# A change to a kernel

A Trainium2 kernel in Tile for eight cores. Each change is traced through the code before it is run; then its result is given, and at the end why.

## The inputs

From the reference program:

~~~python
kernel_name = 'mk_decoder_postln_d1_seqx_r8_07e46f'
~~~

The reference program's inputs, by name, type and shape, before any split over the cores:

~~~text
x: bfloat16 [4, 256, 256]
ctx_1024: bfloat16 [4, 256, 128]
L0_attn_w_qkv: bfloat16 [6144, 256]
L0_attn_w_o: bfloat16 [256, 2048]
L0_xattn_Wq: bfloat16 [128, 128]
L0_xattn_bq: bfloat16 [128]
L0_xattn_Wk: bfloat16 [128, 128]
L0_xattn_bk: bfloat16 [128]
L0_ffn_weight: bfloat16 [256, 256]
L0_ffn_gate_w: bfloat16 [8, 256]
L0_ffn_A_w: bfloat16 [8, 16, 256]
L0_ffn_B_w: bfloat16 [8, 256, 16]
~~~

## The kernel

This version passes the check below.

~~~python
import functools
import numpy as np
import ml_dtypes
import concourse.bass as bass
from concourse import mybir
from concourse.masks import make_identity
from concourse.libnrt import (
    PhysicalAddress,
    get_dma_mask_from_physical,
    logical_to_physical_core_id,
    TRN2_NUM_CORES_PER_NODE,
)
from concourse.kernels.custom_comms.operand import DstId, remote_transfer
BF = mybir.dt.bfloat16
F = mybir.dt.float32
AF = mybir.ActivationFunctionType
ALU = mybir.AluOpType
AX = mybir.AxisListType
NODE = TRN2_NUM_CORES_PER_NODE
EPS = 1e-5
NEG = -1e30
HEADS = 4
CHIP = [list(range(8))]
@functools.cache
def phys_of(node_id):
    return [logical_to_physical_core_id(lg, node_id, trn_type="TRN2") for lg in range(NODE)]
def pick(mask, n, taken=0):
    free = [e for e in range(16) if (mask & ~taken) >> e & 1][:n]
    assert len(free) == n, (hex(mask), hex(taken), n)
    return sum(1 << e for e in free)
def input_shard_spec():
    return {
        "x": ("core_a", None, None),
        "ctx_1024": (("core_a", "core_b"), None, None),
        "L0_attn_w_o": (None, ("core_b", "hbm")),
    }
def rope_tables():
    inv = (1.0 / 10000.0 ** (np.arange(0, 128, 2, dtype=np.float32) / 128)).astype(np.float32)
    ang = np.arange(256, dtype=np.float32)[None, :] * np.concatenate([inv, inv])[:, None]
    return np.concatenate([np.cos(ang), np.sin(ang)], axis=1).astype(ml_dtypes.bfloat16)
def mask_tables():
    i = np.arange(128)[:, None]
    c = np.arange(128)[None, :]
    ok0 = (c <= i) & (c > i - 64)
    ok1 = ok0 | ((i < 64) & (c > 64 + i))
    z = np.float32(0.0)
    return np.concatenate([np.where(o, z, np.float32(NEG)) for o in (ok0, ok1)], axis=1).astype(ml_dtypes.bfloat16)
ORDER_A = """
XT0 XT1 eXT0:D eXT1:D Tq0 Tk0 eTq0:D eTk0:A Tq1 Pq01 eTq1:A Pq00 eq01:D Tk1 eq00:A Pk00 eTk1:D Pk01 mq00:D
ek00:A Pq11 mq01:D ek01:A CT rq01:D Pq10 rq00:P eCT:A mk00:D Tv eq11:A mk01:D CP eq10:A eTv:D Pk11 rk01:P
eCP:A Pk10 rk00:D ek11:A mq11:D CE mq10:P ek10:A M0 cmax M1 S0 mk10:D cexp mk11:D V1 N0 V0 rk10:P eV1:A V3
rq10:D E0a N1 M2 rq11:P V2 eV0:A rk11:D cnorm E0b M3 FI S1 E1a eV3:D n0:P eV2:A TW N2 E1b MIX FF N3 E2a CM
n1:P eTW:D TP0 E2b eFF:D E3a TP1 n2:P eTP0:D eTP1:D O0 E3b n3a:D O1 LO eO0:A TP2 n3b:D TP3a eO1:A Y0 eTP2:D
eCM:A eTP3a:D TP3b O2 eTP3b:D O3a eO2:A O3b Y1 eO3b:D eO3a:A Y2 eLO Y3 FS B0 yp0:D yp1:A
"""
ORDER_B = """
eFS:A eB0:A B1 B2 eB1:D eB2:A
"""
def kernel(tc, ins, outs):
    nc = tc.nc
    PE, ACT, DVE, POOL, SP = nc.tensor, nc.scalar, nc.vector, nc.gpsimd, nc.sync
    w = ins["L0_attn_w_qkv"]
    x = ins["x"][:, :, :].flatten_outer_dims()
    wo = ins["L0_attn_w_o"][:, :]
    ctx = ins["ctx_1024"][:, :, :].flatten_outer_dims()
    out = outs[0][:, :, :].flatten_outer_dims()
    with (
        tc.tile_pool(name="sb", bufs=1) as sb,
        tc.tile_pool(name="ps", bufs=1, space=bass.MemoryType.PSUM) as ps,
    ):
        def tp(name="tp"):
            return ps.tile([128, 1024], BF, name=name, tag="tp", bufs=2)
        def mm(name="mm"):
            return ps.tile([128, 512], F, name=name, tag="mm", bufs=6)
        def S(name, shape, dt=BF):
            return sb.tile(shape, dt, name=name)
        def warm(n=1):
            acc = mm("warm")
            for _ in range(n):
                PE.matmul(acc[:], hot[:, 0:128], hot[:], start=True, stop=True)
        one = S("one", [1, 256])
        DVE.memset(one[:], 1.0)
        hot = S("hot", [128, 512])
        DVE.memset(hot[:], 0.0)
        rope = S("rope", [128, 2, 256])
        xn = S("xn", [128, 4, 256])
        wn = S("wn", [128, 12, 256])
        ctxn = S("ctxn", [128, 2, 128])
        mask = S("mask", [128, 256])
        won = S("won", [128, 2, 512])
        fwn = S("fwn", [128, 2, 256])
        an = S("an", [128, 256])
        gn = S("gn", [8, 256])
        bn = S("bn", [128, 2, 8, 16])
        xo = S("xo", [128, 256])
        wqk = S("wqk", [128, 2, 128])
        bqk = S("bqk", [1, 256])
        def load_w(eng, j, i, t, n):
            eng.dma_start(
                wn[:, 4 * i + t : 4 * i + t + n, :],
                w[bass.ds(j * 512 + 2048 * i + 128 * t, 128 * n), :].rearrange("(t p) d -> p t d", p=128),
            )
        with tc.manual_schedule(engines={mybir.EngineType.SP, mybir.EngineType.Activation, mybir.EngineType.Pool}):
            SP.dma_start(xn[:], x.rearrange("(t p) d -> p t d", p=128))
            SP.dma_start(ctxn[:], ctx.rearrange("(t p) d -> p t d", p=128))
            ja = ACT.partition_id() % 4
            js = SP.partition_id() % 4
            load_w(ACT, ja, 0, 0, 2)
            load_w(ACT, ja, 1, 0, 2)
            load_w(ACT, ja, 1, 2, 2)
            ACT.preload_act_table_set("natural_log_exp_and_others")
            load_w(SP, js, 0, 2, 2)
            SP.dma_start(rope[:], nc.inline_tensor(rope_tables(), name="rope_tab")[:, :].rearrange("p (a n) -> p a n", a=2))
            load_w(SP, js, 2, 0, 4)
            SP.dma_start(mask[:], nc.inline_tensor(mask_tables(), name="mask_tab")[:, :])
            SP.dma_start(won[:], wo.rearrange("(t p) i -> p t i", p=128))
            SP.dma_start(fwn[:], ins["L0_ffn_weight"][:, :].rearrange("(t p) h -> p t h", p=128))
            SP.dma_start(an[:], ins["L0_ffn_A_w"][:, :, :].flatten_outer_dims())
            SP.dma_start(gn[:], ins["L0_ffn_gate_w"][:, :])
            for t in range(2):
                SP.dma_start(bn[:, t], ins["L0_ffn_B_w"][:, t * 128 : t * 128 + 128, :].rearrange("e p r -> p e r"))
            SP.dma_start(xo[:], x[bass.ds(js * 128, 128), :])
            idn = S("idn", [128, 128])
            make_identity(nc, idn[:])
            POOL.dma_start(wqk[:, 0, :], ins["L0_xattn_Wq"][:, :])
            POOL.dma_start(wqk[:, 1, :], ins["L0_xattn_Wk"][:, :])
            POOL.dma_start(bqk[:, 0:128], ins["L0_xattn_bq"][:].rearrange("(o p) -> o p", o=1))
            POOL.dma_start(bqk[:, 128:256], ins["L0_xattn_bk"][:].rearrange("(o p) -> o p", o=1))
            cen = S("cen", [128, 2, 2, 256])
            C = cen[:, 0]
            IC = cen[:, 1]
            DVE.memset(cen[:, 0], -1.0 / 256)
            DVE.memset(cen[:, 1], -2.0 / 256)
            for a in range(2):
                for t in range(2):
                    DVE.tensor_scalar(cen[:, a, t, t * 128 : t * 128 + 128], idn[:], -(a + 1.0) / 256, None, ALU.add)
            bigU = S("bigU", [128, 2, 512])
            every = S("every", [128, 8, 256])
            POOL.tensor_scalar(bigU[:, :, 256:512], C, EPS**0.5, None, ALU.mult)
            POOL.memset(every[:], 0.0)
        xT = S("xT", [128, 2, 512])
        wT = S("wT", [128, 3, 2, 512])
        qk = S("qk", [128, 2, 2, 2, 512])
        tt1 = S("tt1", [128, 2, 2, 2, 1024])
        qr = S("qr", [128, 2, 2, 2, 512])
        v = S("v", [128, 4, 512])
        vm = S("vm", [128, 2, 512])
        woT = S("woT", [128, HEADS, 256])
        yp = S("yp", [128, 4, 2, 128])
        zr = S("zr", [128, 4, 2, 128])
        fin = S("fin", [128, 256])
        oT = S("oT", [128, HEADS, 512])
        nmax = S("nmax", [128, 4, 4], F)
        ssum = S("ssum", [128, 4, 4], F)
        srec = S("srec", [128, 4, 4], F)
        pe_ = S("pexp", [128, 4, 4, 128])
        pn = S("pnrm", [128, 4, 4, 128])
        pT = S("pT", [128, 4, 4, 128])
        ps_of = {}
        copy_on = {"A": ACT.copy, "D": DVE.tensor_copy}
        eng_of = {"D": DVE, "P": POOL}
        def pe_xt(k):
            pt = ps_of["XT", k] = tp()
            for t in range(4):
                PE.transpose(pt[:, t * 128 : t * 128 + 128], xn[:, t, k * 128 : k * 128 + 128], idn[:])
        def ev_xt(e, k):
            copy_on[e](xT[:, k, :], ps_of["XT", k][:, 0:512])
        def pe_tw(i, hp):
            pt = ps_of["T", i, hp] = tp()
            for k in range(2):
                for t in range(2):
                    dst = pt[:, k * 256 : k * 256 + 256].rearrange("p (a h f) -> p h a f", h=2, a=2)[:, t]
                    PE.transpose(dst, wn[:, 4 * i + 2 * hp + t, k * 128 : k * 128 + 128], idn[:])
        def ev_tw(e, i, hp):
            copy_on[e](wT[:, i, :, hp * 256 : hp * 256 + 256], ps_of["T", i, hp][:, 0:512].rearrange("p (k n) -> p k n", k=2))
        def pe_tv():
            pt = ps_of["Tv"] = tp()
            for k in range(2):
                for t in range(4):
                    o = (k * 4 + t) * 128
                    PE.transpose(pt[:, o : o + 128], wn[:, 8 + t, k * 128 : k * 128 + 128], idn[:])
        def ev_tv(e):
            copy_on[e](wT[:, 2].rearrange("p k n -> p (k n)"), ps_of["Tv"][:])
        def pe_proj(i, hp, a):
            acc = ps_of["P", i, hp, a] = mm()
            for k in range(2):
                o = hp * 256 + a * 128
                PE.matmul(acc[:], wT[:, i, k, o : o + 128], xT[:, k, :], start=k == 0, stop=k == 1)
        def ev_proj(e, i, hp, a):
            acc, dst, sc = ps_of["P", i, hp, a], qk[:, i, hp, a, :], 128.0**-0.5 if i == 0 else 1.0
            if e == "A":
                ACT.activation(dst, acc[:], AF.Copy, scale=sc)
            else:
                DVE.tensor_scalar(dst, acc[:], sc, None, ALU.mult)
        def rope_mul(e, i, hp, s):
            src = qk[:, i, hp].rearrange("p a (b n) -> p (a b) n", b=2)
            dst = tt1[:, i, hp].rearrange("p s (g n) -> p s g n", n=256)
            eng_of[e].tensor_tensor(dst[:, s], src, rope[:, s : s + 1, :].broadcast_to([128, 4, 256]), ALU.mult)
        def rope_add(e, i, hp, a):
            t = tt1[:, i, hp].rearrange("p s (a n) -> p s a n", a=2)
            eng_of[e].tensor_tensor(qr[:, i, hp, a], t[:, 0, a], t[:, 1, 1 - a], ALU.add if a else ALU.subtract)
        def pe_v(t):
            acc = ps_of["V", t] = mm()
            for k in range(2):
                PE.matmul(acc[:], xT[:, k, t * 128 : t * 128 + 128], wT[:, 2, k, :], start=k == 0, stop=k == 1)
        def ev_v(e, t):
            copy_on[e](v[:, t, :], ps_of["V", t][:])
        def mix_v():
            vv = v[:].rearrange("p (b t) n -> p b t n", t=2)
            SP.dma_start(vm[64:128], vv[64:128, :, 0, :])
            SP.dma_start(vm[0:64], vv[0:64, :, 1, :])
        def pe_wo():
            pt = ps_of["TW"] = tp()
            for h in range(HEADS):
                for t in range(2):
                    PE.transpose(pt[:, h * 256 + t * 128 : h * 256 + t * 128 + 128], won[:, t, h * 128 : h * 128 + 128], idn[:])
        def ev_wo(e):
            copy_on[e](woT[:].rearrange("p h n -> p (h n)"), ps_of["TW"][:])
        ctxT = S("ctxT", [128, 512])
        cq = S("cq", [128, 2, 256])
        cmax = S("cmax", [128, 2], F)
        csum = S("csum", [128, 2], F)
        crec = S("crec", [128, 2], F)
        cexp = S("cexp", [128, 2, 256])
        catt = S("catt", [128, 2, 256])
        mT = S("mT", [128, 2, 256])
        ffn = S("ffn", [128, 2, 392])
        lb = S("lb", [128, 256])
        bigF = S("bigF", [128, 2, 392])
        def pe_ctx():
            pt = ps_of["CT"] = tp()
            for t in range(2):
                PE.transpose(pt[:, t * 128 : t * 128 + 128], ctxn[:, t, :], idn[:])
                PE.transpose(pt[:, 256 + t * 128 : 256 + t * 128 + 128], wqk[:, t, :], idn[:])
        def ev_ctx(e):
            copy_on[e](ctxT[:], ps_of["CT"][:, 0:512])
        def pe_cq():
            acc = ps_of["CP"] = mm()
            for t in range(2):
                dst = acc[:, t * 256 : t * 256 + 256]
                PE.matmul(dst, ctxT[:, 256 + t * 128 : 384 + t * 128], ctxT[:, 0:256], start=True, stop=False)
                PE.matmul(dst, bqk[:, t * 128 : t * 128 + 128], one[:], start=False, stop=True)
        def ev_cq(e):
            copy_on[e](cq[:].rearrange("p t n -> p (t n)"), ps_of["CP"][:])
        def pe_energy():
            acc = ps_of["CE"] = mm()
            for t in range(2):
                PE.matmul(acc[:, t * 256 : t * 256 + 256], cq[:, 0, t * 128 : t * 128 + 128], cq[:, 1, :], start=True, stop=True)
        def ctx_max():
            DVE.tensor_reduce(cmax[:], ps_of["CE"][:].rearrange("p (t n) -> p t n", t=2), AX.X, ALU.max, negate=True)
        def ctx_exp():
            for t in range(2):
                ACT.activation(
                    cexp[:, t, :], ps_of["CE"][:, t * 256 : t * 256 + 256], AF.Exp, bias=cmax[:, t : t + 1], accum_out=csum[:, t : t + 1]
                )
        def ctx_norm():
            DVE.reciprocal(crec[:], csum[:])
            for t in range(2):
                DVE.scalar_tensor_tensor(catt[:, t, :], cexp[:, t, :], crec[:, t : t + 1], IC[:, t, :], ALU.mult, ALU.add)
        def pe_map():
            acc = ps_of["CM"] = mm()
            for o in range(2):
                for t in range(2):
                    PE.matmul(acc[:, o * 256 : o * 256 + 256], C[:, t, o * 128 : o * 128 + 128], catt[:, t, :], start=t == 0, stop=t == 1)
        def ev_map(e):
            copy_on[e](mT[:].rearrange("p t n -> p (t n)"), ps_of["CM"][:])
        def pe_ffn():
            acc = ps_of["FF"] = mm()
            for o in range(2):
                dst = acc[:, o * 256 : o * 256 + 256]
                for t in range(2):
                    PE.matmul(dst, fwn[:, t, o * 128 : o * 128 + 128], C[:, t, :], start=t == 0, stop=t == 1)
        def add_identity():
            for t in range(2):
                blk = fwn[:, t, t * 128 : t * 128 + 128]
                POOL.tensor_tensor(blk, blk, idn[:], ALU.add)
        def ev_ffn(e):
            copy_on[e](ffn[:, :, 136:392], ps_of["FF"][:].rearrange("p (t n) -> p t n", t=2))
        def pe_ag():
            pt = ps_of["FS"] = tp()
            for o in range(2):
                PE.transpose(pt[:, o * 136 : o * 136 + 128], an[:, o * 128 : o * 128 + 128], idn[:])
                PE.transpose(pt[:, o * 136 + 128 : o * 136 + 136], gn[:, o * 128 : o * 128 + 128], idn[0:8, 0:8])
        def ev_ag(e):
            copy_on[e](ffn[:, :, 0:136], ps_of["FS"][:, 0:272].rearrange("p (t n) -> p t n", t=2))
        def pe_lora():
            acc = ps_of["LO"] = mm()
            for t in range(2):
                PE.matmul(acc[:, 0:256], bn[:, t].rearrange("p e r -> p (e r)"), C[:, t, :], start=t == 0, stop=t == 1)
        def ev_lora():
            ACT.activation(lb[:], ps_of["LO"][:, 0:256], AF.Copy, scale=16.0)
        def pe_big(n):
            acc = ps_of["B", n] = mm()
            if n == 0:
                for o in range(2):
                    for t in range(2):
                        PE.matmul(acc[:, o * 256 : o * 256 + 256], mT[:, t, o * 128 : o * 128 + 128], C[:, t, :], start=t == 0, stop=t == 1)
            else:
                o = n - 1
                for t in range(2):
                    PE.matmul(acc[:, 0:392], mT[:, t, o * 128 : o * 128 + 128], ffn[:, t, :], start=t == 0, stop=t == 1)
        def ev_big(e, n):
            if n == 0:
                copy_on[e](bigU[:, :, 0:256], ps_of["B", 0][:].rearrange("p (t n) -> p t n", t=2))
            else:
                copy_on[e](bigF[:, n - 1, :], ps_of["B", n][:, 0:392])
        def pe_mask(h):
            ps_of["S", h] = mm("S")
            m2 = mask[:].rearrange("p (o n) -> p o n", o=1).broadcast_to([128, 2, 256])
            PE.matmul(ps_of["S", h][:], idn[:], m2, start=True, stop=False, skip_group_check=True)
        def pe_scores(hp):
            g = dict(start=False, stop=True, skip_group_check=True)
            for o, qa, qn, ka, kn, c in ((0, 0, 128, 0, 128, 0), (0, 128, 128, 128, 64, 128), (0, 128, 64, 64, 64, 192), (64, 192, 64, 192, 64, 192)):
                for b in range(2):
                    for a in range(2):
                        for hl in range(2):
                            P = slice(hl * 64, hl * 64 + 64)
                            q = qr[P, 0, hp, a, b * 256 + qa : b * 256 + qa + qn]
                            kk = qr[P, 1, hp, a, b * 256 + ka : b * 256 + ka + kn]
                            PE.matmul(ps_of["S", 2 * hp + hl][o : o + qn, b * 256 + c : b * 256 + c + kn], q, kk, **g)
        def row_max(h):
            DVE.tensor_reduce(nmax[:, h], ps_of["S", h][:].rearrange("p (t n) -> p t n", t=4), AX.X, ALU.max, negate=True)
        def exps(h, ts):
            for t in ts:
                ACT.activation(
                    pe_[:, h, t, :],
                    ps_of["S", h][:, t * 128 : t * 128 + 128],
                    AF.Exp,
                    bias=nmax[:, h, t : t + 1],
                    accum_out=ssum[:, h, t : t + 1],
                )
        def normalize(e, h, ts):
            n = slice(ts[0], ts[-1] + 1)
            DVE.reciprocal(srec[:, h, n], ssum[:, h, n])
            if e == "P":
                POOL.tensor_tensor(
                    pn[:, h], pe_[:, h], srec[:, h].rearrange("p (t o) -> p t o", o=1).broadcast_to([128, 4, 128]), ALU.mult
                )
            else:
                for t in ts:
                    DVE.tensor_scalar(pn[:, h, t, :], pe_[:, h, t, :], srec[:, h, t : t + 1], None, ALU.mult)
        def pe_pt(h, ts):
            pt = ps_of["TP", h, ts[0]] = tp("pT")
            for t in ts:
                PE.transpose(pt[:, t * 128 : t * 128 + 128], pn[:, h, t, :], idn[:])
        def ev_pt(e, h, ts):
            n = slice(ts[0] * 128, ts[-1] * 128 + 128)
            copy_on[e](pT[:, h].rearrange("p t n -> p (t n)")[:, n], ps_of["TP", h, ts[0]][:, n])
        def pe_o(h, bs):
            acc = ps_of["O", h, bs[0]] = mm("O")
            hs = slice(h * 128, h * 128 + 128)
            for b in bs:
                o0 = b * 256
                pa, pb = pT[:, h, 2 * b, :], pT[:, h, 2 * b + 1, :]
                va, vb = v[:, 2 * b, hs], v[:, 2 * b + 1, hs]
                PE.matmul(acc[:, o0 : o0 + 128], va, pa, start=True, stop=True)
                PE.matmul(acc[:, o0 + 128 : o0 + 192], vm[:, b, hs], pb[:, 0:64], start=True, stop=True)
                PE.matmul(acc[:, o0 + 192 : o0 + 256], vb, pb[:, 64:128], start=True, stop=True)
        def ev_o(e, h, bs):
            n = slice(bs[0] * 256, bs[-1] * 256 + 256)
            copy_on[e](oT[:, h, n], ps_of["O", h, bs[0]][:, n])
        def pe_y(h):
            for t in range(2):
                if h == 0:
                    ps_of["Y", t] = mm("Y")
                PE.matmul(ps_of["Y", t][:], woT[:, h, t * 128 : t * 128 + 128], oT[:, h, :], start=h == 0, stop=h == HEADS - 1)
        def ev_y(e, t):
            copy_on[e](yp[:, :, t, :], ps_of["Y", t][:].rearrange("p (c n) -> p c n", c=4))
        def send_y(cc, sem):
            for arm in tc.SwitchCoreId([mybir.EngineType.Pool], n=4 * NODE):
                lg, psrc = arm.logical % NODE, arm.pa.phys
                tab = phys_of(arm.node_id_4 & 1)
                me = lg % 4
                taken, tr = 0, []
                for i in range(4):
                    pd = tab[lg - me + i]
                    m = pick(get_dma_mask_from_physical(psrc, pd), 4, taken)
                    taken |= m
                    pa = PhysicalAddress.from_phys(pd)
                    tr.append(
                        remote_transfer(
                            dst_ids=[DstId(rid=pa.rid, pnc=pa.pnc)], dma_engine_mask=m, remote_sem=sem.sem, src=yp[:, i], dst=zr[:, me]
                        )
                    )
                cc.remote_dma_fused(tr)
        all4 = (0, 1, 2, 3)
        tasks = {"W": warm, "MIX": mix_v, "Tv": pe_tv, "eTv": ev_tv, "TW": pe_wo, "eTW": ev_wo, "CT": pe_ctx, "eCT": ev_ctx}
        tasks |= {"CP": pe_cq, "eCP": ev_cq, "CE": pe_energy, "cmax": ctx_max, "cexp": ctx_exp, "cnorm": ctx_norm, "CM": pe_map}
        tasks |= {"eCM": ev_map, "FI": add_identity, "FF": pe_ffn, "eFF": ev_ffn, "FS": pe_ag, "eFS": ev_ag, "LO": pe_lora, "eLO": ev_lora}
        for n in range(4):
            tasks |= {f"V{n}": (pe_v, n), f"eV{n}": (ev_v, n), f"M{n}": (pe_mask, n), f"N{n}": (row_max, n), f"Y{n}": (pe_y, n)}
            tasks |= {f"E{n}a": (exps, n, (0, 1)), f"E{n}b": (exps, n, (2, 3))}
            tasks |= {f"n{n}": (normalize, n, all4), f"TP{n}": (pe_pt, n, all4), f"eTP{n}": (ev_pt, n, all4)}
            tasks |= {f"O{n}": (pe_o, n, (0, 1)), f"eO{n}": (ev_o, n, (0, 1))}
            for i, p in enumerate("ab"):
                ts = (2 * i, 2 * i + 1)
                tasks |= {f"n{n}{p}": (normalize, n, ts), f"TP{n}{p}": (pe_pt, n, ts), f"eTP{n}{p}": (ev_pt, n, ts)}
                tasks |= {f"O{n}{p}": (pe_o, n, (i,)), f"eO{n}{p}": (ev_o, n, (i,))}
        for n in range(3):
            tasks |= {f"B{n}": (pe_big, n), f"eB{n}": (ev_big, n)}
        for n in range(2):
            tasks |= {f"XT{n}": (pe_xt, n), f"eXT{n}": (ev_xt, n), f"S{n}": (pe_scores, n), f"yp{n}": (ev_y, n)}
            for i, c in enumerate("qk"):
                tasks |= {f"T{c}{n}": (pe_tw, i, n), f"eT{c}{n}": (ev_tw, i, n)}
                for a in range(2):
                    tasks |= {f"P{c}{n}{a}": (pe_proj, i, n, a), f"e{c}{n}{a}": (ev_proj, i, n, a)}
                    tasks |= {f"m{c}{n}{a}": (rope_mul, i, n, a), f"r{c}{n}{a}": (rope_add, i, n, a)}
        def issue(order):
            for item in order.split():
                name, _, e = item.partition(":")
                t = tasks[name]
                f, args = (t[0], t[1:]) if isinstance(t, tuple) else (t, ())
                f(*([e] if e else []), *args)
        epsq = S("epsq", [128, 1], F)
        DVE.memset(epsq[:], EPS * EPS)
        ET = mybir.EngineType
        with tc.collective(replica_groups=CHIP, shared_outs=[zr[:], every[:]], sems=3) as cc, tc.manual_schedule(
            engines={ET.PE, ET.Activation, ET.DVE, ET.Pool}
        ):
            s1, s2, s3 = cc.sems
            warm(5)
            issue(ORDER_A)
            send_y(cc, s1)
            issue(ORDER_B)
            zps = [mm("z"), mm("z")]
            for t in range(2):
                PE.matmul(zps[t][:, 0:128], xo[:, t * 128 : t * 128 + 128], idn[:], start=True, stop=False)
            cc.wait_inc(s1, 16, acquire=[zr[:]])
            zT = S("zT", [128, 2, 128])
            for t, copy in ((0, DVE.tensor_copy), (1, ACT.copy)):
                for p in range(4):
                    PE.matmul(zps[t][:, 0:128], idn[:], zr[:, p, t, :], start=False, stop=p == 3)
                copy(zT[:, t, :], zps[t][:, 0:128])
            f1 = mm("f1")
            f2 = mm("f2")
            for t in range(2):
                PE.matmul(f1[:], zT[:, t, :], bigU[:, t, :], start=t == 0, stop=t == 1)
            for t in range(2):
                PE.matmul(f2[:, 0:392], zT[:, t, :], bigF[:, t, :], start=t == 0, stop=False, skip_group_check=True)
            junk = S("junk", [128, 512])
            su = S("su", [128, 8], F)
            ACT.activation(junk[:], f1[:], AF.Square, accum_out=su[:, 0:1])
            gt = f2[:, 128:136]
            mx = S("mx", [128, 8], F)
            DVE.max(mx[:], gt)
            msk = S("msk", [128, 8], F)
            DVE.tensor_scalar(msk[:], gt, mx[:, 1:2], NEG, ALU.is_lt, ALU.mult)
            gm = S("gm", [128, 8], F)
            DVE.scalar_tensor_tensor(gm[:], gt, mx[:, 0:1], msk[:], ALU.subtract, ALU.add)
            v2 = S("v2", [128, 4], F)
            ACT.activation(v2[:, 1:2], su[:, 0:1], AF.Ln, scale=1.0 / 256, bias=epsq[:])
            ACT.activation(v2[:, 2:3], v2[:, 1:2], AF.Exp, scale=-0.5)
            e2 = S("e2", [128, 1], F)
            DVE.tensor_scalar(e2[:], su[:, 0:1], EPS / 256, EPS**3, ALU.mult, ALU.add)
            ge = S("ge", [128, 8], F)
            gs = S("gs", [128, 1], F)
            ACT.activation(ge[:], gm[:], AF.Exp, scale=v2[:, 2:3], accum_out=gs[:])
            rs = S("rs", [128, 1], F)
            DVE.reciprocal(rs[:], gs[:])
            tt = S("tt", [128, 8, 16])
            DVE.scalar_tensor_tensor(
                tt[:],
                f2[:, 0:128].rearrange("p (e r) -> p e r", e=8),
                rs[:],
                ge[:].rearrange("p (e o) -> p e o", o=1).broadcast_to([128, 8, 16]),
                ALU.mult,
                ALU.mult,
            )
            pt = tp("tT")
            PE.transpose(pt[:, 0:128], tt[:].rearrange("p e r -> p (e r)"), idn[:])
            tT = S("tT", [128, 128])
            DVE.tensor_copy(tT[:], pt[:, 0:128])
            PE.matmul(f2[:, 136:392], tT[:], lb[:], start=False, stop=True, skip_group_check=True)
            ACT.activation(junk[:, 0:256], f2[:, 136:392], AF.Square, accum_out=su[:, 1:2])
            v3 = S("v3", [128, 4], F)
            ACT.activation(v3[:, 1:2], su[:, 1:2], AF.Ln, scale=1.0 / 256, bias=e2[:])
            ACT.activation(v3[:, 2:3], v3[:, 1:2], AF.Exp, scale=-0.5)
            ACT.activation(fin[:], f2[:, 136:392], AF.Copy, scale=v3[:, 2:3])
            for arm in tc.SwitchCoreId([mybir.EngineType.Pool], n=4 * NODE):
                lg, psrc = arm.logical % NODE, arm.pa.phys
                tab = phys_of(arm.node_id_4 & 1)
                me = lg % 8
                pd = tab[lg - me]
                pa = PhysicalAddress.from_phys(pd)
                m = pick(get_dma_mask_from_physical(psrc, pd), 16 if me < 4 else 8)
                cc.remote_dma_fused(
                    [
                        remote_transfer(
                            dst_ids=[DstId(rid=pa.rid, pnc=pa.pnc)], dma_engine_mask=m, remote_sem=(s2 if me < 4 else s3).sem, src=fin[:], dst=every[:, me]
                        )
                    ]
                )
                if me == 0:
                    cc.wait_inc(s2, 4 * 16, acquire=[every[:, 0:4]])
                    cc.wait_inc(s3, 4 * 8, acquire=[every[:, 4:8]])
        SP.dma_start(out[0:512].rearrange("(r p) d -> p r d", p=128), every[:, 0:4])
        ACT.dma_start(out[512:1024].rearrange("(r p) d -> p r d", p=128), every[:, 4:8])
~~~

## The check

Each version is built for the chip and then run in the instruction-level simulator with its race detector on. The run must end, and the outputs must be finite and agree with the reference within bounds. A version can fail by a data race, a semaphore race, a deadlock, NaN or inf, wrong values, a read of memory that it has not written, or a refusal by the build. The simulator fills memory that was never written with NaN and refuses most reads of bytes that still belong to an earlier tile. Tile gives a tile its slot at its first write; tiles of one tag take their slots in the order in which the code first writes them, while other ready work may be reordered; a deadlock over slots is found when the kernel is built. The race detector takes semaphore waits and drains, with what follows from them, as order. Queue order serves between TensorE's matmuls and transposes, except in the row-tile case below; on another engine it does not order a compute instruction's write after an earlier compute instruction's read, whatever the distance. It also counts as data races, when nothing orders them, two engines on one PSUM bank and 32-partition quadrant, reads included; two matmuls from different row tiles of one tiling mode into one bank and quadrant; and two Pool instructions in which different Q7 cores both read or both write the same 16 partitions, the cores being counted from each operand's start partition. A wait on an engine's compute instruction covers its earlier compute instructions. Most reads of SBUF or PSUM bytes last written under another tensor's name are refused, padding included.

## Change 1, to the kernel above

~~~diff
--- before.py
+++ after.py
@@ -44,14 +44,15 @@
     ok0 = (c <= i) & (c > i - 64)
     ok1 = ok0 | ((i < 64) & (c > 64 + i))
     z = np.float32(0.0)
-    return np.concatenate([np.where(o, z, np.float32(NEG)) for o in (ok0, ok1)], axis=1).astype(ml_dtypes.bfloat16)
+    m = np.concatenate([np.where(o, z, np.float32(NEG)) for o in (ok0, ok1)], axis=1)
+    return np.concatenate([m, np.roll(m, 64, axis=0)], axis=1).astype(ml_dtypes.bfloat16)
 ORDER_A = """
 XT0 XT1 eXT0:D eXT1:D Tq0 Tk0 eTq0:D eTk0:A Tq1 Pq01 eTq1:A Pq00 eq01:D Tk1 eq00:A Pk00 eTk1:D Pk01 mq00:D
 ek00:A Pq11 mq01:D ek01:A CT rq01:D Pq10 rq00:P eCT:A mk00:D Tv eq11:A mk01:D CP eq10:A eTv:D Pk11 rk01:P
-eCP:A Pk10 rk00:D ek11:A mq11:D CE mq10:P ek10:A M0 cmax M1 S0 mk10:D cexp mk11:D V1 N0 V0 rk10:P eV1:A V3
-rq10:D E0a N1 M2 rq11:P V2 eV0:A rk11:D cnorm E0b M3 FI S1 E1a eV3:D n0:P eV2:A TW N2 E1b MIX FF N3 E2a CM
-n1:P eTW:D TP0 E2b eFF:D E3a TP1 n2:P eTP0:D eTP1:D O0 E3b n3a:D O1 LO eO0:A TP2 n3b:D TP3a eO1:A Y0 eTP2:D
-eCM:A eTP3a:D TP3b O2 eTP3b:D O3a eO2:A O3b Y1 eO3b:D eO3a:A Y2 eLO Y3 FS B0 yp0:D yp1:A
+eCP:A Pk10 rk00:D ek11:A mq11:D CE mq10:P ek10:A M0 cmax S0 mk10:D cexp mk11:D V1 N0 V0 rk10:P eV1:A V3 rq10:D
+X0 E0 N1 M1 rq11:P V2 eV0:A rk11:D X1 cnorm FI S1 E1 eV3:D Z0:P n0:P eV2:A R0 TW N2 MIXa MIXb FF N3 X2 E2 CM
+Z1:P n1:P eTW:D X3 R1 TP0 eFF:D E3a TP1 Z2:P n2:P eTP0:D R2 eTP1:D O0 E3b n3a:D O1 LO eO0:A TP2 n3b:D TP3a
+eO1:A Y0 eTP2:D eCM:A eTP3a:D TP3b O2 eTP3b:D O3a eO2:A O3b Y1 eO3b:D eO3a:A Y2 eLO Y3 FS B0 yp0:D yp1:A
 """
 ORDER_B = """
 eFS:A eB0:A B1 B2 eB1:D eB2:A
@@ -86,7 +87,7 @@
         xn = S("xn", [128, 4, 256])
         wn = S("wn", [128, 12, 256])
         ctxn = S("ctxn", [128, 2, 128])
-        mask = S("mask", [128, 256])
+        mask = S("mask", [128, 2, 256])
         won = S("won", [128, 2, 512])
         fwn = S("fwn", [128, 2, 256])
         an = S("an", [128, 256])
@@ -112,7 +113,7 @@
             load_w(SP, js, 0, 2, 2)
             SP.dma_start(rope[:], nc.inline_tensor(rope_tables(), name="rope_tab")[:, :].rearrange("p (a n) -> p a n", a=2))
             load_w(SP, js, 2, 0, 4)
-            SP.dma_start(mask[:], nc.inline_tensor(mask_tables(), name="mask_tab")[:, :])
+            SP.dma_start(mask[:], nc.inline_tensor(mask_tables(), name="mask_tab")[:, :].rearrange("p (a n) -> p a n", a=2))
             SP.dma_start(won[:], wo.rearrange("(t p) i -> p t i", p=128))
             SP.dma_start(fwn[:], ins["L0_ffn_weight"][:, :].rearrange("(t p) h -> p t h", p=128))
             SP.dma_start(an[:], ins["L0_ffn_A_w"][:, :, :].flatten_outer_dims())
@@ -150,8 +151,10 @@
         zr = S("zr", [128, 4, 2, 128])
         fin = S("fin", [128, 256])
         oT = S("oT", [128, HEADS, 512])
-        nmax = S("nmax", [128, 4, 4], F)
+        nmax = S("nmax", [128, 4, 4])
         ssum = S("ssum", [128, 4, 4], F)
+        hs1 = S("hs1", [128, 4, 4, 64])
+        hs2 = S("hs2", [128, 4, 4, 32])
         srec = S("srec", [128, 4, 4], F)
         pe_ = S("pexp", [128, 4, 4, 128])
         pn = S("pnrm", [128, 4, 4, 128])
@@ -205,10 +208,9 @@
                 PE.matmul(acc[:], xT[:, k, t * 128 : t * 128 + 128], wT[:, 2, k, :], start=k == 0, stop=k == 1)
         def ev_v(e, t):
             copy_on[e](v[:, t, :], ps_of["V", t][:])
-        def mix_v():
-            vv = v[:].rearrange("p (b t) n -> p b t n", t=2)
-            SP.dma_start(vm[64:128], vv[64:128, :, 0, :])
-            SP.dma_start(vm[0:64], vv[0:64, :, 1, :])
+        def mix_v(t):
+            p = slice(64 - 64 * t, 128 - 64 * t)
+            SP.dma_start(vm[p], v[:].rearrange("p (b t) n -> p b t n", t=2)[p, :, t, :])
         def pe_wo():
             pt = ps_of["TW"] = tp()
             for h in range(HEADS):
@@ -304,41 +306,47 @@
                 copy_on[e](bigU[:, :, 0:256], ps_of["B", 0][:].rearrange("p (t n) -> p t n", t=2))
             else:
                 copy_on[e](bigF[:, n - 1, :], ps_of["B", n][:, 0:392])
-        def pe_mask(h):
-            ps_of["S", h] = mm("S")
-            m2 = mask[:].rearrange("p (o n) -> p o n", o=1).broadcast_to([128, 2, 256])
-            PE.matmul(ps_of["S", h][:], idn[:], m2, start=True, stop=False, skip_group_check=True)
+        def pe_mask(hp):
+            L, U = slice(0, 64), slice(64, 128)
+            for hl, parts in ((0, ((L, L), (U, U))), (1, ((L, U), (U, L)))):
+                acc = ps_of["S", 2 * hp + hl] = mm("S")
+                for src, dst in parts:
+                    m2 = mask[src, hl : hl + 1, :].broadcast_to([64, 2, 256])
+                    PE.matmul(acc[dst], idn[src, src], m2, start=True, stop=False, skip_group_check=True)
         def pe_scores(hp):
             g = dict(start=False, stop=True, skip_group_check=True)
-            for o, qa, qn, ka, kn, c in ((0, 0, 128, 0, 128, 0), (0, 128, 128, 128, 64, 128), (0, 128, 64, 64, 64, 192), (64, 192, 64, 192, 64, 192)):
-                for b in range(2):
-                    for a in range(2):
+            for b in range(2):
+                for a in range(2):
+                    for q0, k0, kn, c in ((0, 0, 128, 0), (64, 0, 128, 0), (128, 128, 64, 128), (192, 128, 128, 128), (128, 64, 64, 192)):
                         for hl in range(2):
                             P = slice(hl * 64, hl * 64 + 64)
-                            q = qr[P, 0, hp, a, b * 256 + qa : b * 256 + qa + qn]
-                            kk = qr[P, 1, hp, a, b * 256 + ka : b * 256 + ka + kn]
-                            PE.matmul(ps_of["S", 2 * hp + hl][o : o + qn, b * 256 + c : b * 256 + c + kn], q, kk, **g)
+                            q = qr[P, 0, hp, a, b * 256 + q0 : b * 256 + q0 + 64]
+                            kk = qr[P, 1, hp, a, b * 256 + k0 : b * 256 + k0 + kn]
+                            PE.matmul(ps_of["S", 2 * hp + hl][q0 % 128 : q0 % 128 + 64, b * 256 + c : b * 256 + c + kn], q, kk, **g)
         def row_max(h):
             DVE.tensor_reduce(nmax[:, h], ps_of["S", h][:].rearrange("p (t n) -> p t n", t=4), AX.X, ALU.max, negate=True)
-        def exps(h, ts):
+        def pe_shift(h):
+            m = nmax[:, h].rearrange("p (t o) -> p t o", o=1).broadcast_to([128, 4, 128])
+            PE.matmul(ps_of["S", h][:], idn[:], m, start=False, stop=True, skip_group_check=True)
+        def exps(h):
+            ACT.activation(pe_[:, h].rearrange("p t n -> p (t n)"), ps_of["S", h][:], AF.Exp)
+        def exps_sum(h, ts):
             for t in ts:
-                ACT.activation(
-                    pe_[:, h, t, :],
-                    ps_of["S", h][:, t * 128 : t * 128 + 128],
-                    AF.Exp,
-                    bias=nmax[:, h, t : t + 1],
-                    accum_out=ssum[:, h, t : t + 1],
-                )
-        def normalize(e, h, ts):
+                ACT.activation(pe_[:, h, t, :], ps_of["S", h][:, t * 128 : t * 128 + 128], AF.Exp, accum_out=ssum[:, h, t : t + 1])
+        def fold(e, h):
+            eng_of[e].tensor_tensor(hs1[:, h], pe_[:, h, :, 0:64], pe_[:, h, :, 64:128], ALU.add)
+            eng_of[e].tensor_tensor(hs2[:, h], hs1[:, h, :, 0:32], hs1[:, h, :, 32:64], ALU.add)
+        def row_rec(h):
+            DVE.tensor_reduce(ssum[:, h], hs2[:, h], AX.X, ALU.add)
+            DVE.reciprocal(srec[:, h], ssum[:, h])
+        def normalize(e, h):
+            bc = srec[:, h].rearrange("p (t o) -> p t o", o=1).broadcast_to([128, 4, 128])
+            eng_of[e].tensor_tensor(pn[:, h], pe_[:, h], bc, ALU.mult)
+        def normalize_half(e, h, ts):
             n = slice(ts[0], ts[-1] + 1)
             DVE.reciprocal(srec[:, h, n], ssum[:, h, n])
-            if e == "P":
-                POOL.tensor_tensor(
-                    pn[:, h], pe_[:, h], srec[:, h].rearrange("p (t o) -> p t o", o=1).broadcast_to([128, 4, 128]), ALU.mult
-                )
-            else:
-                for t in ts:
-                    DVE.tensor_scalar(pn[:, h, t, :], pe_[:, h, t, :], srec[:, h, t : t + 1], None, ALU.mult)
+            for t in ts:
+                DVE.tensor_scalar(pn[:, h, t, :], pe_[:, h, t, :], srec[:, h, t : t + 1], None, ALU.mult)
         def pe_pt(h, ts):
             pt = ps_of["TP", h, ts[0]] = tp("pT")
             for t in ts:
@@ -384,22 +392,22 @@
                     )
                 cc.remote_dma_fused(tr)
         all4 = (0, 1, 2, 3)
-        tasks = {"W": warm, "MIX": mix_v, "Tv": pe_tv, "eTv": ev_tv, "TW": pe_wo, "eTW": ev_wo, "CT": pe_ctx, "eCT": ev_ctx}
+        tasks = {"W": warm, "MIXa": (mix_v, 0), "MIXb": (mix_v, 1), "Tv": pe_tv, "eTv": ev_tv, "TW": pe_wo, "eTW": ev_wo, "CT": pe_ctx, "eCT": ev_ctx}
         tasks |= {"CP": pe_cq, "eCP": ev_cq, "CE": pe_energy, "cmax": ctx_max, "cexp": ctx_exp, "cnorm": ctx_norm, "CM": pe_map}
         tasks |= {"eCM": ev_map, "FI": add_identity, "FF": pe_ffn, "eFF": ev_ffn, "FS": pe_ag, "eFS": ev_ag, "LO": pe_lora, "eLO": ev_lora}
         for n in range(4):
-            tasks |= {f"V{n}": (pe_v, n), f"eV{n}": (ev_v, n), f"M{n}": (pe_mask, n), f"N{n}": (row_max, n), f"Y{n}": (pe_y, n)}
-            tasks |= {f"E{n}a": (exps, n, (0, 1)), f"E{n}b": (exps, n, (2, 3))}
-            tasks |= {f"n{n}": (normalize, n, all4), f"TP{n}": (pe_pt, n, all4), f"eTP{n}": (ev_pt, n, all4)}
+            tasks |= {f"V{n}": (pe_v, n), f"eV{n}": (ev_v, n), f"N{n}": (row_max, n), f"Y{n}": (pe_y, n)}
+            tasks |= {f"E{n}a": (exps_sum, n, (0, 1)), f"E{n}b": (exps_sum, n, (2, 3)), f"E{n}": (exps, n), f"X{n}": (pe_shift, n)}
+            tasks |= {f"n{n}": (normalize, n), f"Z{n}": (fold, n), f"R{n}": (row_rec, n), f"TP{n}": (pe_pt, n, all4), f"eTP{n}": (ev_pt, n, all4)}
             tasks |= {f"O{n}": (pe_o, n, (0, 1)), f"eO{n}": (ev_o, n, (0, 1))}
             for i, p in enumerate("ab"):
                 ts = (2 * i, 2 * i + 1)
-                tasks |= {f"n{n}{p}": (normalize, n, ts), f"TP{n}{p}": (pe_pt, n, ts), f"eTP{n}{p}": (ev_pt, n, ts)}
+                tasks |= {f"n{n}{p}": (normalize_half, n, ts), f"TP{n}{p}": (pe_pt, n, ts), f"eTP{n}{p}": (ev_pt, n, ts)}
                 tasks |= {f"O{n}{p}": (pe_o, n, (i,)), f"eO{n}{p}": (ev_o, n, (i,))}
         for n in range(3):
             tasks |= {f"B{n}": (pe_big, n), f"eB{n}": (ev_big, n)}
         for n in range(2):
-            tasks |= {f"XT{n}": (pe_xt, n), f"eXT{n}": (ev_xt, n), f"S{n}": (pe_scores, n), f"yp{n}": (ev_y, n)}
+            tasks |= {f"XT{n}": (pe_xt, n), f"eXT{n}": (ev_xt, n), f"S{n}": (pe_scores, n), f"M{n}": (pe_mask, n), f"yp{n}": (ev_y, n)}
             for i, c in enumerate("qk"):
                 tasks |= {f"T{c}{n}": (pe_tw, i, n), f"eT{c}{n}": (ev_tw, i, n)}
                 for a in range(2):
~~~

### Trace

1. The diff in order.
 - `mask_tables` also returns `np.roll(m, 64, axis=0)`; the table becomes [128, 512].
 - `ORDER_A` gains X (shift), Z (fold), R (row sum and reciprocal), MIXa and MIXb; M0 and M1 each cover a head pair; E0..E2 are single.
 - `mask` becomes [128, 2, 256], and its DMA is rearranged to match.
 - `nmax` becomes bf16; `hs1` and `hs2` are new.
 - `mix_v` is split by t.
 - `pe_mask` becomes four 64-row matmuls over two "mm" tiles.
 - `pe_scores` uses 64-column blocks.
 - `pe_shift`, `exps`, `exps_sum`, `fold`, `row_rec`, `normalize` and `normalize_half` are new or altered.
 - `tasks` is renamed to suit.

2. Mask table. Slice a=0 is m and a=1 is m rolled by 64 rows, so row r of a=1 is m[(r-64)%128]. `pe_mask` for hl=1 sends src 0:64 to dst 64:128. Source row 3 of a=1 is m[67], and it lands on row 67. Src 64:128 goes to dst 0:64: row 70 is m[6], on row 6. The values are right. `idn[src, src]` is a 64x64 identity. The DMA view `"p (a n) -> p a n"` has the shape of `mask`. Growth is 512 bytes per partition for `mask`, 2048 for `hs1` and 1024 for `hs2`, less 32 for `nmax`: small.

3. Scores. For b=0 the five entries are (0,0,128,0), (64,0,128,0), (128,128,64,128), (192,128,128,128) and (128,64,64,192). Rows 0:64 of the second tile get keys 128:192 in columns 128:192 and keys 64:128 in columns 192:256. Rows 64:128 get keys 128:256 in columns 128:256. The earlier version gave the same keys to the same columns. For b=1, a=1 only the offsets and the second RoPE half change. Each 64-row block starts at partition 0 or 64. Coverage is complete.

4. Accumulation bits. Is a mask cleared by its sibling? In `S0`, the first `start=True` clears quadrants 0-1 and the second clears quadrants 2-3; the Trainium skill's PSUM page limits a clear to the bank times the quadrants written. Each start covers all 512 columns. `start=False` scores then add. This closes.

5. Row tiles. Which row tile writes which quadrant? For hl=0 the parts are `((L, L), (U, U))`: row tile 0 writes quadrants 0-1, row tile 64 writes quadrants 2-3. The scores for hl=0 use `P = slice(0, 64)`, row tile 0, with output rows 0:64 and 64:128. The second entry, q0=64, writes bank `S0`, rows 64:128, from row tile 0, and the mask there came from row tile 64. Both are K=64, M=64, one tiling mode. For hl=1, rows 64:128 take the mask from row tile 0 and scores from row tile 64.

6. Does a wait order those two? On TensorE the order is `M0`, then `S0`. The scores wait for `rq00:P`, `rk00:D`, `rq01:D` and `rk01:P`, all issued before `M0` and none waiting on it. Queue order does not serve across row tiles, and the Trainium skill's PSUM page says software must synchronise such tiles. A genuine conflict therefore stands between mask and scores. The old mask used all 128 rows, a different tiling mode.

7. `pe_shift`. `X0` adds -max through `idn` to all 128 rows, `start=False`, after `row_max` wrote bf16 `nmax`. The bits are set by the mask, so it adds. The rounded maximum is subtracted equally from every key of a row, and the exponent sum uses the same shifted scores, so softmax is unchanged up to rounding. A stationary `idn` and a bf16 moving operand with step 0 are legal. The max reduction into bf16 picks a value and accumulates nothing. X0 follows N0, X1 follows N1, X2 follows N2 and X3 follows N3.

8. Exponentials. `exps` covers the whole bank after the shift; `E3a` and `E3b` use `exps_sum` with `accum_out` into `ssum[:, 3]`. `X3` precedes `E3a` in the text. `n3a` reads `ssum[:, 3, 0:2]` after `E3a`, and `n3b` follows `E3b`. Head 3 is complete.

9. Fold. `Z0:P` reads `pe_[:, 0]` after `E0` and writes `hs1`, then `hs2`. All operands are SBUF, start at partition 0 and span 128 partitions, so each Q7 core reads what it wrote itself. 128 columns fold to 64, then 32, and `row_rec` reduces 32 into `ssum`. The arithmetic closes.

10. Normalize for heads 0..2. The new `normalize` no longer computes a reciprocal; it reads `bc = srec[:, h]...`. The only writers of `srec` are `row_rec` (`DVE.reciprocal(srec[:, h], ssum[:, h])`) and `normalize_half` for head 3. Where does R stand against n? The text is `Z0:P n0:P eV2:A R0`. `issue` walks the list left to right and calls each function at once, so `n0` is traced before `R0`.

11. Could Tile still order `R0` first? Tile tracks dependencies through the access history in the order of the code. At `n0` the history of `srec` holds no write: `R0`, `R1`, `R2`, `n3a` and `n3b` all come later. The recorded relation is therefore write-after-read, `R0` after `n0`, the reverse of the need. Pool is in the manual schedule, so `n0` keeps its place behind `Z0`. No memset of `srec` exists.

12. The other heads: `Z1:P n1:P eTW:D X3 R1` and `Z2:P n2:P eTP0:D R2`. The same reversal occurs in both. `n1` reads `srec[:, 1]` and `n2` reads `srec[:, 2]`, each before its only writer. In the old code `normalize` issued the reciprocal itself, so the read followed its write. The read at `n0` is thus of bytes that nothing has written, on a tile not yet given a slot by any write. If the read were let through, NaN would go into `pn`, `pT` and `oT`.

13. Remaining places. `MIXa` reads `v` tiles 0 and 2 on partitions 64:128 after `eV0` and `eV2`; `MIXb` reads tiles 1 and 3 on partitions 0:64 after `eV1` and `eV3`. Both evacuations are traced before them, and `vm` halves are disjoint. `M1` stands before `S1`, with the same row-tile conflict as step 5 unless a wait of `S1` happens to cover it.

14. Weighing. Two faults remain. The row-tile conflict of step 6 comes earlier in simulated time. The read of `srec` before any write is visible from program order alone and is certain on every schedule; it may stop the version while it is built, or at the read of unwritten bytes. How the builder treats a read with no earlier write is not printed. The read of never-written `srec` ranks first, with the data race on banks `S0` and `S1` as the close alternative.

Verdict before the run: it reads memory that it has not written, or goes out of bounds (chance of passing: 3 in 100).

### Result

The version failed with a data race.

~~~text
concourse.bass_interp.WorkerRaceCondition: Worker process crashed during simulation: 1 (exit code 1), 2 (exit code 1), 3 (exit code 1), 4 (exit code 1), 5 (exit code 1), 6 (exit code 1), 7 (exit code 1), 8 (exit code 1)
Worker 1 raised bass_rust.PsumBankConflict: PSUM bank conflict (core 0): PE WRITE(S_308) and the earlier PE WRITE(S_308) both use PSUM bank 2, partitions 64-95, and nothing orders them: the earlier instruction is PE instruction #130 and engine PE is only synchronized with PE instructions through #114. PSUM collision: two Tensor Engine matmuls from different row tiles (stationary operands at SBUF partitions 64 and 0, tiling mode 64x64) write the same PSUM bank quadrant (partitions 64-127 and 64-127) without ordering. The PE array runs different row tiles of one tiling mode concurrently; on trn2 [cut]
Prior Instruction I-310 :  PE Matmult out=[dt.float32@S_308_set+32768:[[512, 64], [1, 512]]] in=[dt.bfloat16@mask_108_set+32768:[[512, 64], [0, 2], [1, 256]], dt.bfloat16@idn_140_set+8256:[[128, 64], [1, 64]]] start_tensor_calc=True stop_tensor_calc=False tile_size=(64, 64) tile_position=(64, 64) ldweights=False  layer=timed_kernel
Current Instruction I-317 :  PE Matmult out=[dt.float32@S_308_set+32768:[[512, 64], [1, 128]]] in=[dt.bfloat16@qr_165_set+2048:[[4096, 64], [1, 128]], dt.bfloat16@qr_165_set+64:[[4096, 64], [1, 64]]] start_tensor_calc=False stop_tensor_calc=True tile_size=(64, 64) tile_position=(0, 64) ldweights=False  layer=timed_kernel
Prior Instruction Traceback:
File "kernel.py", line 430, in kernel
issue(ORDER_A)
File "kernel.py", line 421, in issue
f(*([e] if e else []), *args)
File "kernel.py", line 315, in pe_mask
PE.matmul(acc[dst], idn[src, src], m2, start=True, stop=False, skip_group_check=True)
Current Instructio
~~~

## Trying a fix

Step 6 found it: I-310 is the mask write to `S_308` rows 64:128 from row tile 64, I-317 the scores from row tile 0, both 64x64. The mask needs the scores' row tile. Steps 10 to 12's reversed `srec` reads are mended too.

~~~diff
--- before.py
+++ after.py
@@ -51,6 +51,6 @@
 ek00:A Pq11 mq01:D ek01:A CT rq01:D Pq10 rq00:P eCT:A mk00:D Tv eq11:A mk01:D CP eq10:A eTv:D Pk11 rk01:P
 eCP:A Pk10 rk00:D ek11:A mq11:D CE mq10:P ek10:A M0 cmax S0 mk10:D cexp mk11:D V1 N0 V0 rk10:P eV1:A V3 rq10:D
-X0 E0 N1 M1 rq11:P V2 eV0:A rk11:D X1 cnorm FI S1 E1 eV3:D Z0:P n0:P eV2:A R0 TW N2 MIXa MIXb FF N3 X2 E2 CM
-Z1:P n1:P eTW:D X3 R1 TP0 eFF:D E3a TP1 Z2:P n2:P eTP0:D R2 eTP1:D O0 E3b n3a:D O1 LO eO0:A TP2 n3b:D TP3a
+X0 E0 N1 M1 rq11:P V2 eV0:A rk11:D X1 cnorm FI S1 E1 eV3:D Z0:P eV2:A R0 n0:P TW N2 MIXa MIXb FF N3 X2 E2 CM
+Z1:P eTW:D X3 R1 n1:P TP0 eFF:D E3a TP1 Z2:P eTP0:D R2 n2:P eTP1:D O0 E3b n3a:D O1 LO eO0:A TP2 n3b:D TP3a
 eO1:A Y0 eTP2:D eCM:A eTP3a:D TP3b O2 eTP3b:D O3a eO2:A O3b Y1 eO3b:D eO3a:A Y2 eLO Y3 FS B0 yp0:D yp1:A
 """
@@ -309,8 +309,8 @@
         def pe_mask(hp):
             L, U = slice(0, 64), slice(64, 128)
-            for hl, parts in ((0, ((L, L), (U, U))), (1, ((L, U), (U, L)))):
+            for hl, parts in ((0, ((L, L, 0), (L, U, 1))), (1, ((U, L, 1), (U, U, 0)))):
                 acc = ps_of["S", 2 * hp + hl] = mm("S")
-                for src, dst in parts:
-                    m2 = mask[src, hl : hl + 1, :].broadcast_to([64, 2, 256])
+                for src, dst, r in parts:
+                    m2 = mask[src, r : r + 1, :].broadcast_to([64, 2, 256])
                     PE.matmul(acc[dst], idn[src, src], m2, start=True, stop=False, skip_group_check=True)
         def pe_scores(hp):
~~~

Each bank now takes mask and scores from one row tile, `hl * 64`. The rolled rows 0:64 hold m[64:128] and rows 64:128 hold m[0:64], so the values stay right. Each `n` now follows its `R`, and the added Pool waits close no cycle. No tile is added. The risks left are the bf16 folds' rounding, a slot deadlock through the new waits, and a race between the full-array `pe_shift` and other writes. Chance of passing: 84 in 100.

The patched version passed the check.

The run confirms that each bank's 64-row mask and score matmuls may share a row tile, and that the order with `R` before `n` builds without a slot deadlock; nothing was run on a chip. The patch cures the fault and keeps the change. It gives up any overlap of mask matmuls from two row tiles into one bank, and the early place of `n0` to `n2` in `ORDER_A`. The `ORDER_A` hunk was not tested alone.

## Why change 1 failed

The deciding rule is in the message and in the Trainium skill's PSUM page: two row tiles of one mode may not write one bank and quadrant unordered, and their place in TensorE's queue does not order them. Before the change the mask used the full `idn[:]`, another tiling mode, and each head's scores came from one row tile. Such a pair can go wrong on a chip: the page reports error 1004 from four columns up, and silently wrong sums at one or two.

The trace in hindsight. Step 14 went wrong. Steps 5 and 6 had found the exact pair, and then `srec` was ranked first as "certain on every schedule". The mask and score conflict is just as certain, since no wait of `S0` covers `M0`. It also comes first along the data chain: `n0` stands behind `Z0:P`, which reads what `E0` writes from the bank that `S0` fills. The message also shows that the build did not stop at the early read of `srec`: the simulation started.

The second fault, `Z0:P n0:P eV2:A R0` and its two sisters, stands in the failing version, but no run shows its effect. In the patched version `R0` precedes `n0:P`, `R1` precedes `n1:P` and `R2` precedes `n2:P`. Step 13's conflict between `M1` and `S1` follows from the same lines of `pe_mask` and has no message of its own.

To carry over. When a full-height matmul into a PSUM bank is split into 64-row pieces, compare each piece's row tile with that of every other matmul of the same tiling mode into the same bank and quadrant; where they differ, a wait or an explicit drain must order the two. When two faults are found, follow the data chain to see which instruction must run first.
